# A change to a kernel

A Trainium2 kernel in raw Bass. Each change is traced through the code before it is run; then its result is given, and at the end why.

## The inputs

From the reference program:

~~~python
kernel_name = 'mk_xattn_ffn_d1_seqx_r4_6fd75a'
~~~

The reference program's inputs, by name, type and shape:

~~~text
x: float32 [1, 2048, 256]
ctx_1024: float32 [1, 1601, 256]
mask_BxS2_bk0: bool [1, 1601]
L0_xattn_ln_x_g: float32 [256]
L0_xattn_ln_x_b: float32 [256]
L0_xattn_ln_l_g: float32 [256]
L0_xattn_ln_l_b: float32 [256]
L0_xattn_q_gamma: float32 [64]
L0_xattn_k_gamma: float32 [64]
L0_xattn_W_q: float32 [256, 256]
L0_xattn_W_kv: float32 [256, 512]
L0_xattn_W_out: float32 [256, 256]
L0_xattn_b_out: float32 [256]
L0_ffn_w1: float32 [1024, 256]
L0_ffn_conv_w: float32 [1024, 1, 3]
L0_ffn_conv_b: float32 [1024]
L0_ffn_w2: float32 [256, 1024]
~~~

## The kernel

This version passes the check below. Parts that the changes do not touch are left out, as marked.

~~~python
from contextlib import ExitStack
import numpy as np
import concourse.bass as bass
from concourse import mybir
ALU = mybir.AluOpType
ACT = mybir.ActivationFunctionType
AX = mybir.AxisListType
F32 = mybir.dt.float32
F16 = mybir.dt.float16
BF16 = mybir.dt.bfloat16
I32 = mybir.dt.int32
# ... lines 12 to 17 stand in the diff
MASKED = -60000.0
SAFE = 78.0
SHIFT = -4.0
SHRINK = 1.0 - 0.75 / 256.0
class Chain:
    def __init__(self, engine, sem, before=0, passed=None):
        self.engine, self.sem, self.before, self.n, self.passed = engine, sem, before, 0, passed
    def __call__(self, instruction):
        self.n += 1
        instruction.then_inc(self.sem, 1)
        self.engine.wait_ge(self.sem, self.before + self.n)
        if self.passed is not None:
            self.engine.sem_inc(self.passed, 1)
# ... lines 31 to 35 left out
):
    S, D = x.shape[1], x.shape[2]
# ... lines 38 to 40 left out
    H = INNER // DH
    HID = w1.shape[0]
    T = S // P
    KD = D // P
    J = HID // P
# ... lines 46 to 49 left out
    NT = 2 * (XP + CP)
    QUAD = 4
# ... lines 52 to 54 left out
    NCH = S // CHUNK
    SUB = CHUNK // P
    VW = 2 * DH + 1
# ... lines 58 to 65 stand in the diff
    crow = ctx_in.rearrange("a s d -> (a s) d")
    es = ExitStack()
    with es:
        def sb(name, shape, dt):
            return es.enter_context(nc.sbuf_tensor(name, shape, dt))
        def sem(name):
            return es.enter_context(nc.semaphore(name))
        sc = [es.enter_context(nc.psum_tensor(f"sc{i}", [P, 2, 512], F32)) for i in range(2)]
        heads = es.enter_context(nc.psum_tensor("heads", [P, 2, 512], F32))
        bx = es.enter_context(nc.psum_tensor("bx", [P, 512], F32))
        by = es.enter_context(nc.psum_tensor("by", [P, 512], F32))
        bank = [sc[0][:, 0, :], sc[0][:, 1, :], sc[1][:, 0, :], sc[1][:, 1, :], heads[:, 0, :], heads[:, 1, :], bx[:, :], by[:, :]]
        xs = sb("xs", [P, NT, D], F32)
# ... lines 79 to 90 left out
        w1t = sb("w1t", [P, KD, HID], F16)
        w2t = sb("w2t", [P, J, D], F16)
        ident = sb("ident", [P, P], F32)
        ident16 = sb("ident16", [P, P], F16)
        ones = sb("ones", [P, P], F32)
# ... lines 96 to 99 left out
        cw = sb("cw", [P, J, 3], F32)
        cb = sb("cb", [P, J], F32)
# ... lines 102 to 106 left out
        wmean = sb("wmean", [P, 4], F32)
        st = sb("st", [P, 2, 6], F32)
        mv = sb("mv", [P, 2, 2], F32)
        rs = sb("rs", [P, 4, 2], F32)
        ss = sb("ss", [P, 3, 2 * 2 * H], F32)
        rec = sb("rec", [P, 2, SUB], F32)
        fst = sb("fst", [P, 2, 6], F32)
# ... lines 114 to 120 stand in the diff
            at[0] += words
            assert at[0] <= arena.shape[1]
            return arena[:, at[0] - words:at[0]]
        wqkv = view(KD * 3 * INNER).rearrange("p (k n) -> p k n", k=KD)
        z = view(2 * D).rearrange("p (t d) -> p t d", t=2)
# ... lines 126 to 134 left out
        xd = view(KD * 2 * (S + 2) // 2).bitcast(F16).rearrange("p (k e c) -> p k e c", k=KD, e=2)
# ... lines 136 to 140 left out
        kqs = prob[:, 0, 0, :].bitcast(F16).rearrange("p (e c) -> p e c", e=2)
        mqs = prob[:, 0, 1, :]
        mrow = strip[:, :]
        shrow = strip[:, :].bitcast(F16).rearrange("p (h c) -> p h c", h=H)
        w1raw = xs[:, T + J:T + 2 * J, :].rearrange("p j d -> p (j d)")
# ... lines 146 to 160 stand in the diff
            count_ready scale_ready limit_ready max_ps max_step max_taken qst_ready kq_ready shift_col shift_ps
            shift_ready mrow_ready mcol_ps kb_ready stats_step rstd_step rstd_ready z_ready zt_ready
            lnt_ready proj_ready raw_ready vhi_ready vlo_ready sq_ready ss_ready rms_ready qkn_ready
# ... lines 164 to 172 stand in the diff
        scores_ready = [sem(f"scores_ready{j}") for j in range(QUAD)]
        exp_done = [sem(f"exp_done{j}") for j in range(QUAD)]
# ... lines 175 to 177 left out
        stored = [sem(f"stored{i}") for i in range(2)]
        block = es.enter_context(nc.Block())
        pq = bank[0].rearrange("p (t g c) -> p t g c", t=2, g=HP)
        zt = bank[1].rearrange("p (k t c) -> p k t c", k=KD, t=2)
# ... lines 182 to 195 stand in the diff
        def quads_of(engine):
            engine.wait_ge(s["count_ready"], 1)
            return engine.value_load(counti[64:65, 0:1], min_val=1, max_val=CP // 2) + XP // 2
        def unsafe(engine):
            engine.wait_ge(s["limit_ready"], 1)
            return engine.value_load(counti[64:65, 1:2], min_val=0, max_val=1)
        def projections(engine, turn):
# ... lines 203 to 214 left out
            with engine.If(nq > XP // 2 + 1):
                with engine.Fori(XP // 2, nq - 1) as n:
                    turn(n * 2, 0, C, C, C, C)
                    turn(n * 2 + 1, 1, C, C, C, C)
# ... lines 219 to 234 stand in the diff
            sp.dma_start(wqkv[:, :, 0:INNER], w_q.rearrange("(k p) n -> p k n", p=P)).then_inc(s["w_proj"], 16)
            sp.dma_start(wqkv[:, :, INNER:3 * INNER], w_kv.rearrange("(k p) n -> p k n", p=P)).then_inc(s["w_proj"], 16)
            for n in range(1, XP):
                sp.dma_start(xs[:, 2 * n:2 * n + 2, :], xt[:, 2 * n:2 * n + 2, :]).then_inc(d_x[n], 16)
# ... lines 239 to 246 left out
            sp.dma_start(xs[0:CREST, T + 2 * CFULL, :], crow[0:CREST, :]).then_inc(d_c[CFULL], 16)
            sp.dma_start(wout[:, :, :], w_out.rearrange("(k p) n -> p k n", p=P)).then_inc(s["w_rest"], 16)
            with nc.allow_non_contiguous_dma(reason="a few hundred numbers, one per partition"):
                sp.dma_start(cw[:, :, :], conv_w.rearrange("(j p) a t -> p j (a t)", p=P)).then_inc(s["w_rest"], 16)
                sp.dma_start(cb[:, :], conv_b.rearrange("(j p) -> p j", p=P)).then_inc(s["w_rest"], 16)
                sp.dma_start(bout[:, :], b_out.rearrange("(a d) -> a d", a=1).to_broadcast([P, D])).then_inc(s["w_rest"], 16)
            for d in d_x + d_c:
                sp.wait_ge(d, 16)
                sp.sem_inc(s["pairs_in"], 1)
            nq = quads_of(sp)
            def stage_keys(g, n, i, first=False):
                for pr in range(2):
                    if not first:
                        wait(sp, scores_ready[2 * pr + 1], n)
                        sp.sem_inc(s["passed"], 1)
                    sp.dma_start(kst[:, pr, :, :, :], kk[:, g, bass.ds(i * QUAD + 2 * pr, 2), :, :]).then_inc(k_staged[pr], 16)
# ... lines 263 to 272 left out
            sp.sem_inc(s["passed"], 1)
            sp.wait_ge(s["z_ready"], nq * 2 + 1)
            sp.sem_inc(s["passed"], 1)
            sp.dma_start(w1raw.rearrange("p (j d) -> p j d", j=J), w1.rearrange("(j p) d -> p j d", p=P)).then_inc(s["w_ffn"], 16)
            sp.dma_start(w2raw.rearrange("p (k n) -> p k n", k=KD), w2.rearrange("(k p) n -> p k n", p=P)).then_inc(s["w_ffn"], 16)
# ... lines 278 to 284 left out
            with sp.Fori(1, nq) as i:
                stage_keys(0, nq * ((NCH - 1) * HP) + i, i)
# ... lines 287 to 303 stand in the diff
            g.memset(ident[:], 0.0).then_inc(s["ident_ready"], 1)
            pool.wait_ge(s["ident_ready"], 1)
            g.affine_select(out=ident[:], in_=ident[:], compare_op=ALU.not_equal, fill=1.0, base=0,
                            pattern=[[-1, P]], channel_multiplier=1).then_inc(s["ident_ready"], 1)
            pool.wait_ge(s["ident_ready"], 2)
            g.tensor_copy(ident16[:], ident[:]).then_inc(s["ident_ready"], 1)
# ... lines 310 to 316 stand in the diff
                pool.sem_inc(s["passed"], 1)
                step = Chain(pool, s["rstd_step"], n * 6, s["passed"])
                step(g.tensor_scalar(rs[:, 0, :], mv[:, :, 1], LN_EPS, None, ALU.add))
                dst = 3 if kind == "context" else 1
                step(g.tensor_tensor(rs[:, dst, :], rs[:, 0, :], halves[:, 0:2], ALU.pow))
                if kind == "latent":
# ... lines 323 to 326 left out
                    g.tensor_tensor(rs[:, 3, :], rs[:, 2, :], rs[:, 1, :], ALU.mult).then_inc(s["rstd_ready"], 1)
                else:
                    pool.sem_inc(s["rstd_step"], 4)
                    pool.sem_inc(s["rstd_ready"], 1)
# ... lines 331 to 335 left out
            def turn(i, par, a, b, c, d):
                if a:
                    norm_scale(i + 3, a)
                if c:
                    heads_scale(i + 1, 0 if c == "latent" else H)
            nq = projections(pool, turn)
            def copy_heads(b):
                wait(pool, "ot_ps", b)
                g.tensor_copy(ost, att[:, bass.ds(b * 2, 2), :]).then_inc(s["ost_ready"], 1)
            def prep_scale(b):
                pool.wait_ge(s["prep_step"], 4 * b + 4)
                pool.sem_inc(s["passed"], 1)
                step = Chain(pool, s["rstd2_step"], b, s["passed"])
                step(g.tensor_scalar(frs[:, 0, :], fmv[:, :, 1], LN_EPS, None, ALU.add))
                g.tensor_tensor(frs[:, 1, :], frs[:, 0, :], halves[:, 0:2], ALU.pow).then_inc(s["rstd2_ready"], 1)
            def add_bias(b):
                xb = xs[:, bass.ds(b * 2, 2), :]
                g.tensor_tensor(xb, xb, bout[:, :].rearrange("p (a d) -> p a d", a=1).to_broadcast([P, 2, D]), ALU.add).then_inc(s["xb_ready"], 1)
# ... lines 354 to 357 left out
            with pool.Fori(0, NCH - 1) as c:
                for hp in range(HP):
                    b = c * HP + hp
                    if hp == 0:
                        pool.wait_ge(s["heads_done"], c * HP + HP)
# ... lines 363 to 394 stand in the diff
            e.memset(xs[:, T + 2 * CFULL:NT, :], 0.0)
            e.memset(mu8[64:65, :], 0).then_inc(s["zero_ready"], 1)
# ... lines 397 to 402 left out
            def count_context():
                dve.wait_ge(s["mask_in"], 16 * (CFULL + 1))
                step = Chain(dve, s["count_step"], 1)
# ... lines 406 to 410 left out
                e.tensor_scalar(mrow[64:65, T * P:NT * P], mu8[64:65, :], -MASKED, MASKED + SHIFT,
                                ALU.mult, ALU.add).then_inc(s["mrow_ready"], 1)
            def key_bias():
                dve.wait_ge(s["mcol_ps"], 1)
                e.tensor_copy(kb[:, T:NT], bx[:, 0:NT - T]).then_inc(s["kb_ready"], 1)
            def gamma_product():
                dve.wait_ge(s["w_norm"], 16 * 10)
                step = Chain(dve, s["scale_ready"], 0)
# ... lines 419 to 434 left out
                dve.sem_inc(s["passed"], 1)
# ... lines 436 to 439 left out
                    dve.sem_inc(s["passed"], 1)
# ... lines 441 to 448 left out
            def squares(n, g0):
                wait(dve, "sq_ready", n + 1)
                step = Chain(dve, s["ss_ready"], 2 * n)
# ... lines 452 to 478 left out
            def turn(i, par, a, b, c, d):
# ... lines 480 to 513 left out
                                dve.sem_inc(s["passed"], 1)
# ... lines 515 to 529 left out
            def weights_summed(n):
                dve.wait_ge(s["w_ffn"], 32)
                half = (w1raw, w2raw)[n // 2][:, n % 2 * (HID * D // P // 2):(n % 2 + 1) * (HID * D // P // 2)]
# ... lines 533 to 544 left out
            def weights_mean():
                dve.wait_ge(s["wsum_ps"], 1)
                step = Chain(dve, s["wmean_step"], 0)
                step(e.tensor_reduce(wmean[:, 2:4], bx[:, 0:4].rearrange("p (w n) -> p w n", w=2), AX.X, ALU.add))
                step(e.tensor_scalar(wmean[:, 0:2], wmean[:, 2:4], 1.0 / (HID * D), QUANT_EPS, ALU.mult, ALU.max))
                e.reciprocal(wmean[:, 2:4], wmean[:, 0:2]).then_inc(s["wmean_ready"], 2)
                dve.wait_ge(s["w_rest"], 64)
                e.tensor_scalar(cw[:, :, :], cw[:, :, :], wmean[:, 0:1], None, ALU.mult)
            def remainder(n, j):
                dve.wait_ge(exp_done[j], n + 1)
                e.scalar_tensor_tensor(out=rest[:, j, :, :], in0=prob[:, j, :, :], scalar=SHRINK, in1=probh[:, j, :, :],
                                       op0=ALU.mult, op1=ALU.subtract).then_inc(rest_ready[j], 1)
# ... lines 557 to 560 left out
            def sums_inverted(v):
                dve.wait_ge(s["out_ready"], v + 1)
                e.reciprocal(rec[:, :, :], wide[:, :, :, DH]).then_inc(s["rec_step"], 1)
            def heads_weighed(v, c, hp):
                dst = att[:, bass.ds(c * SUB, SUB), hp * 2 * DH:(hp + 1) * 2 * DH].rearrange("p s (e d) -> p e s d", e=2)
                dve.wait_ge(s["rec_step"], v + 1)
                dve.sem_inc(s["passed"], 1)
# ... lines 568 to 571 left out
            def first_quad(n, v, c, hp):
                remainder(n, 0)
                sums_inverted(v)
# ... lines 575 to 585 stand in the diff
                return xs[:, bass.ds(b * 2 + t, 1), :].rearrange("p a d -> p (a d)")
            def add_attention(b):
                dve.wait_ge(s["y_ps"], b + 1)
                e.tensor_tensor(pair_of_tiles(b), rows_bank(b)[1].rearrange("p (t d) -> p t d", t=2), pair_of_tiles(b), ALU.add).then_inc(s["x1_ready"], 1)
            def row_stats(b):
                dve.wait_ge(s["x1_ready"], b + 1)
                dve.sem_inc(s["passed"], 1)
                for t in range(2):
                    e.bn_stats(fst[:, t, :], tile_of(b, t)).then_inc(s["prep_step"], 1)
            def row_moments(b):
                dve.wait_ge(s["prep_step"], 4 * b + 2)
                dve.sem_inc(s["passed"], 1)
                for t in range(2):
                    e.bn_aggr(fmv[:, t, :], fst[:, t, :]).then_inc(s["prep_step"], 1)
            def row_normed(b):
                dve.wait_ge(s["rstd2_ready"], b + 1)
                dve.sem_inc(s["passed"], 1)
                for t in range(2):
                    last = e.tensor_scalar(y[:, t, :], tile_of(b, t), fmv[:, t, 0:1], frs[:, 1, t:t + 1], ALU.subtract, ALU.mult)
                last.then_inc(s["row_step"], 1)
            def row_largest(b):
                dve.wait_ge(s["row_step"], 7 * b + 1)
                e.tensor_reduce(fq[:, 0, :], y, AX.X, ALU.max, apply_absolute_value=True).then_inc(s["row_step"], 1)
            def row_scale(b):
                dve.wait_ge(s["row_step"], 7 * b + 2)
                e.tensor_scalar(fq[:, 1, :], fq[:, 0, :], QUANT_EPS, 1.0 / 127.0, ALU.max, ALU.mult).then_inc(s["row_step"], 1)
            def row_inverse(b):
                dve.wait_ge(s["row_step"], 7 * b + 3)
                e.reciprocal(fq[:, 2, :], fq[:, 1, :]).then_inc(s["row_step"], 1)
            def row_rounded(b):
                dve.wait_ge(s["row_step"], 7 * b + 4)
                dve.sem_inc(s["passed"], 1)
                for t in range(2):
                    last = e.tensor_scalar(y[:, t, :], y[:, t, :], fq[:, 2, t:t + 1], ROUND, ALU.mult, ALU.add)
                last.then_inc(s["row_step"], 1)
            def row_scaled_back(b):
                dve.wait_ge(s["row_step"], 7 * b + 5)
                dve.sem_inc(s["passed"], 1)
                for t in range(2):
                    last = e.tensor_scalar(y[:, t, :], y[:, t, :], ROUND, fq[:, 1, t:t + 1], ALU.subtract, ALU.mult)
                last.then_inc(s["row_step"], 1)
            def row_high(b):
                dve.wait_ge(s["row_step"], 7 * b + 6)
                wait(dve, "xd_ps", b)
                e.tensor_copy(dq16[:, 0, :, :], y).then_inc(s["row_step"], 1)
            def row_low(b):
                dve.wait_ge(s["row_step"], 7 * b + 7)
                e.tensor_tensor(dq16[:, 1, :, :], y, dq16[:, 0, :, :], ALU.subtract).then_inc(s["dq_ready"], 1)
# ... lines 634 to 657 left out
            with dve.Fori(0, NCH - 1) as c:
                for hp in range(HP):
# ... lines 660 to 679 left out
                    row_high(b)
                    row_low(b)
                    for j in range(1, QUAD):
                        remainder(first + nq - 1, j)
# ... lines 684 to 772 stand in the diff
            with nc.allow_non_contiguous_dma(reason="a few hundred numbers, one per partition"):
                for i, (gain, bias) in enumerate(((ln_l_g, ln_l_b), (ln_x_g, ln_x_b))):
                    act.dma_start(lng[:, i, :, 0], gain.rearrange("(k p) -> p k", p=P)).then_inc(s["w_norm"], 16)
                    act.dma_start(lng[:, i, :, 1], bias.rearrange("(k p) -> p k", p=P)).then_inc(s["w_norm"], 16)
# ... lines 777 to 781 left out
            act.wait_ge(s["consts"], 1)
# ... lines 783 to 789 left out
            def gains(n, kind):
                wait(act, "zt_ready", n + 1)
                wait(act, "proj_ready", n)
                for k in range(KD):
                    last = a_.activation(lnt[:, k, :, :], zt[:, k, :, :], ACT.Identity,
                                         scale=lng[:, kind, k, 0:1], bias=lng[:, kind, k, 1:2])
# ... lines 796 to 809 left out
            def turn(i, par, a, b, c, d):
                if d:
                    k_high(i)
                if d == "latent":
                    q_high(i)
                if b:
                    g0 = 0 if b == "latent" else H
                    wait(act, "qkn_ready", i + 1)
                    evacuate(i + 2, g0, par)
                    square(i + 2, g0, par)
                    v_high(i + 2)
                if a:
                    gains(i + 3, 0 if a == "latent" else 1)
                if isinstance(i, int) and i == -1:
                    act.wait_ge(s["scale_ready"], 2)
# ... lines 825 to 832 left out
                act.sem_inc(s["passed"], 1)
# ... lines 834 to 837 left out
            def heads_t(b):
                act.wait_ge(s["ot_ps"], b + 1)
                a_.activation(ot.rearrange("p t k c -> p (t k c)"), rows_bank(b)[0], ACT.Copy).then_inc(s["ot_ready"], 1)
            def rows_t(b):
                act.wait_ge(s["xd_ps"], b + 1)
                for t in range(2):
                    last = a_.activation(xd[:, :, :, bass.ds(b * 2 * P + t * P + 1, P)],
                                         rows_bank(b)[0].bitcast(F16).rearrange("p (t k e c) -> p t k e c", t=2, k=KD, e=2)[:, t, :, :, :], ACT.Copy)
                last.then_inc(s["xd_ready"], 1)
# ... lines 847 to 857 left out
            with act.Fori(0, NCH - 1) as c:
                for hp in range(HP):
# ... lines 860 to 862 left out
                    for j in range(QUAD):
                        exponential(first + 1, 1, j)
                        if j == 1:
                            heads_t(b)
# ... lines 867 to 915 stand in the diff
                wait(pe, "lnt_ready", n)
                for k in range(KD):
                    for t in range(2):
                        last = t_.transpose(zt[:, k, t, :], z[:, t, k * P:(k + 1) * P], ident[:, :])
# ... lines 920 to 950 left out
            def turn(i, par, a, b, c, d):
                if d:
                    transpose_qk(i, d)
                if b:
                    project(i + 2, b)
                if a:
                    transpose_z(i + 3)
                if isinstance(i, int) and i == XP - 3:
                    mask_columns()
# ... lines 960 to 964 left out
            def transpose_weights(w):
# ... lines 966 to 969 left out
                for j in range(J):
                    for k in range(KD):
                        if w == 0:
                            half, col, src = k, j, j * D + k * P
                        else:
                            half, col, src = j // 4, (j % 4) * KD + k, k * HID + j * P
# ... lines 976 to 982 left out
                pe.sem_inc(s["passed"], 1)
                pe.wait_ge(s["vlo_ready"], nq * 2)
                pe.sem_inc(s["passed"], 1)
# ... lines 986 to 991 left out
                        pe.sem_inc(s["passed"], 1)
# ... lines 993 to 997 left out
                                pe.sem_inc(s["passed"], 1)
# ... lines 999 to 1007 left out
                    pe.sem_inc(s["passed"], 1)
                if j % 2 == 0:
                    pe.wait_ge(k_staged[j // 2], n * 16 + 16)
                    pe.sem_inc(s["passed"], 1)
                wait(pe, exp_done[(j + 2) % QUAD], n + j // 2)
                pe.sem_inc(s["passed"], 1)
# ... lines 1014 to 1023 left out
            def values(hp, n, i, j, first, last_tile):
                pe.wait_ge(rest_ready[j], n + 1)
                for eh in range(2):
                    row = vt[:, bass.ds(i * (QUAD * H) + j * H + hp * 2 + eh, 1), :].rearrange("p a n -> p (a n)")
# ... lines 1028 to 1050 left out
            def transpose_heads(b):
                pe.wait_ge(s["ost_ready"], b + 1)
                if not isinstance(b, int) or b < NB - 2:
                    wait(pe, "xd_ready", b)
                for t in range(2):
                    for k in range(KD):
                        last = t_.transpose(rows_bank(b)[0][:, (t * KD + k) * P:(t * KD + k + 1) * P], ost[:, t, k * P:(k + 1) * P], ident[:, :])
                last.then_inc(s["ot_ps"], 1)
            def out_project(b):
                pe.wait_ge(s["ot_ready"], b + 1)
                wait(pe, "x1_ready", b)
                for t in range(2):
                    for k in range(KD):
                        last = t_.matmul(rows_bank(b)[1][:, t * D:(t + 1) * D], ot[:, t, k, :], wout[:, k, :], start=(k == 0), stop=(k == KD - 1))
# ... lines 1065 to 1072 stand in the diff
                            at_ = ((t * KD + k) * 2 + w) * P
                            last = t_.transpose(rows_bank(b)[0].bitcast(F16)[:, at_:at_ + P], dq16[:, w, t, k * P:(k + 1) * P], ident16[:, :])
                last.then_inc(s["xd_ps"], 1)
# ... lines 1076 to 1110 left out
                largest_scores()
                attention(True)
# ... lines 1113 to 1177 stand in the diff
def kernel(**inputs):
    import numpy as np
# ... lines 1180 to 1192 left out
~~~

## The check

Each version is built for the chip and then run in the instruction-level simulator with its race detector on. The run must end, and the outputs must be finite and agree with the reference within bounds. A version can fail by a data race, a semaphore race, a deadlock, NaN or inf, wrong values, a read of memory that it has not written, or a refusal by the build. The simulator fills memory that was never written with NaN and refuses most reads of bytes that still belong to an earlier tile. The race detector takes semaphore waits and drains, with what follows from them, as order. Queue order serves between TensorE's matmuls and transposes, except in the row-tile case below; on another engine it does not order a compute instruction's write after an earlier compute instruction's read, whatever the distance. It also counts as data races, when nothing orders them, two engines on one PSUM bank and 32-partition quadrant, reads included; two matmuls from different row tiles of one tiling mode into one bank and quadrant; and two Pool instructions in which different Q7 cores both read or both write the same 16 partitions, the cores being counted from each operand's start partition. A wait on an engine's compute instruction covers its earlier compute instructions. Most reads of SBUF or PSUM bytes last written under another tensor's name are refused, padding included.

## Change 1, to the kernel above

~~~diff
--- before.py
+++ after.py
@@ -12,6 +12,8 @@
 U8 = mybir.dt.uint8
 P = 128
 ROUND = 12582912.0
+HALF_AT = 1536.0
+ROUND_HALF = ROUND + float(np.array([HALF_AT], np.float16).view(np.uint16)[0])
 LN_EPS = 1e-5
 RMS_EPS = 1e-8
 QUANT_EPS = 1e-5
@@ -58,8 +60,9 @@
     BT = 2
     BC = BT * P
     NB = T // BT
-    JR = 2
-    ROUNDS = J // JR
+    FB = 4 * P
+    NF = S // FB
+    FT = FB // P
     assert CREST <= P and H == 4 and KD == 2 and DH == 64 and NT == 2 * T and XP == CP == 8 and SUB == H
     xt = x.rearrange("a (t p) d -> p (a t) d", p=P)
     outt = out.rearrange("a (t p) d -> p (a t) d", p=P)
@@ -114,7 +117,9 @@
         fmv = sb("fmv", [P, 2, 2], F32)
         frs = sb("frs", [P, 2, 2], F32)
         fq = sb("fq", [P, 3, 2], F32)
-        fu = sb("fu", [P, 4, BT], F32)
+        fu = sb("fu", [P, 4, FT], F32)
+        edges = sb("edges", [P, J, 2], F32)
+        shifts = sb("shifts", [P, 2], F32)
         arena = sb("arena", [P, 11268], F32)
         at = [0]
         def view(words):
@@ -146,15 +151,10 @@
         w2raw = cbuf[:, 0:KD * HID]
         wq16 = [cbuf[:, KD * HID:KD * HID + J * D // 2].bitcast(F16), w1raw[:, 0:J * D // 2].bitcast(F16)]
         kkf = kk[:, :, :, :, :].rearrange("p g t e c -> p (g t e c)").bitcast(F32)
-        ct = [kkf[:, n * J * BC:(n + 1) * J * BC].rearrange("p (j c) -> p j c", j=J) for n in range(2)]
-        u = [kkf[:, (2 + n) * J * BC:(3 + n) * J * BC].rearrange("p (j c) -> p j c", j=J) for n in range(2)]
+        ct = [kkf[:, n * J * FB:(n + 1) * J * FB].rearrange("p (j c) -> p j c", j=J) for n in range(2)]
         qf = qq[:, :, :, :].rearrange("p e g s -> p (e g s)").bitcast(F32)
-        rt = [qf[:, n * JR * BC:(n + 1) * JR * BC].rearrange("p (j c) -> p j c", j=JR) for n in range(ROUNDS)]
-        uq = qf[:, J * BC:J * BC + J * BC // 2].bitcast(F16).rearrange("p (j c) -> p j c", j=J)
-        after_uq = J * BC + J * BC // 2
-        umx = qf[:, after_uq:after_uq + BC]
-        diag = qf[:, after_uq + BC:after_uq + 2 * BC]
-        bs = qf[:, after_uq + 2 * BC:after_uq + 3 * BC]
+        uf = [qf[:, n * HID:(n + 1) * HID] for n in range(2)]
+        uq = [qf[:, 2 * HID + n * HID // 2:2 * HID + (n + 1) * HID // 2].bitcast(F16) for n in range(2)]
         ores = [cbuf[:, (2 + n) * BT * D:(3 + n) * BT * D].rearrange("p (t d) -> p t d", t=BT) for n in range(2)]
         probh = arena[:, 0:QUAD * 2 * CHUNK].bitcast(BF16).rearrange("p (k e c two) -> p k e c two", k=QUAD, e=2, two=2)[:, :, :, :, 1]
         names = """w_norm w_rest w_proj mask_in w_ffn pairs_in ident_ready consts zero_ready count_step
@@ -164,9 +164,8 @@
             qkt_ready kh_ready kl_ready qh_ready ql_ready wabs_ready wsum_ps wmean_step
             wmean_ready wround_ready wclip_ready wq_ready wt_ps wt_ready out_ready rec_step
             heads_done ost_ready ot_ps ot_ready y_ps xb_ready x1_ready prep_step rstd2_step
-            rstd2_ready dq_ready xd_ps xd_ready h_ps tap_ready left_ready ct_ready tanh_ready
-            u_ready row_step umax_ready umt_ps bs_ready scaled_ready diag_step diag_ready scale_ps
-            uq_ready o_ps res_ready edge_done passed""".split()
+            rstd2_ready dq_ready xd_ps xd_ready h_ps edge_ps center_ready left_ready taps_done edge_step edge_done
+            u_ready row_step ut_ps scale_step scale_back uscale_ready uf_ready uqt_ps uq_ready o_ps res_ready pad_done passed""".split()
         s = {n: sem(n) for n in names}
         d_x = [sem(f"x_in{i}") for i in range(XP)]
         d_c = [sem(f"c_in{i}") for i in range(CFULL + 1)]
@@ -182,14 +181,13 @@
         pqk = [bank[2], bank[3]]
         pv = bank[4].rearrange("p (t h d) -> p t h d", t=2, h=H)
         pk = bank[5].rearrange("p (t g c) -> p t g c", t=2, g=HP)
-        bh = [[bank[0], bank[1]], [bank[2], bank[3]]]
-        row_banks = [(bx[:, :], by[:, :]), (bank[4], bank[5])]
+        hb = [bank[2], bank[3], bank[6]]
+        ut = [sc[0][:, :, :].rearrange("p b c -> p (b c)"), heads[:, :, :].rearrange("p b c -> p (b c)")]
+        uqt = [t[:, 0:512].bitcast(F16) for t in ut]
+        ob, eb = bank[7][:, 0:D], bank[7][:, D:D + 2 * J].rearrange("p (j e) -> p j e", e=2)
+        row_banks = [(bx[:, :], by[:, :]), (bank[0], bank[1]), (bank[4], bank[5])]
         def rows_bank(b):
-            return row_banks[isinstance(b, int) and b >= NB - 2]
-        def last_rows(m):
-            return NB - 2 + m + 2 if isinstance(m, int) and m < 0 else None
-        def rows_ending(m):
-            return last_rows(m - 1) if isinstance(m, int) and m > -2 else None
+            return row_banks[max(0, b - NB + 3) if isinstance(b, int) else 0]
         def wait(engine, name, value):
             if not isinstance(value, int) or value > 0:
                 engine.wait_ge(s[name] if isinstance(name, str) else name, value)
@@ -219,16 +217,6 @@
             turn(nq * 2 - 2, 0, None, None, C, C)
             turn(nq * 2 - 1, 1, None, None, None, C)
             return nq
-        def blocks(engine, turn):
-            turn(-2, 0, True, False, False)
-            turn(-1, 1, True, True, False)
-            turn(0, 0, True, True, True)
-            turn(1, 1, True, True, True)
-            with engine.Fori(0, NB // 2 - 2) as i:
-                turn(i * 2 + 2, 0, True, True, True)
-                turn(i * 2 + 3, 1, True, True, True)
-            turn(NB - 2, 0, False, True, True)
-            turn(NB - 1, 1, False, False, True)
         @block.sync
         def _(sp):
             sp.dma_start(xs[:, 0:2, :], xt[:, 0:2, :]).then_inc(d_x[0], 16)
@@ -287,17 +275,11 @@
             stage_keys(1, nq * ((NCH - 1) * HP + 1), 0)
             with sp.Fori(1, nq) as i:
                 stage_keys(1, nq * ((NCH - 1) * HP + 1) + i, i)
-            sp.sem_inc(stored[1], 16)
-            sp.sem_inc(s["res_ready"], 1)
-            def store(n, par):
-                sp.wait_ge(s["res_ready"], n + 2)
-                sp.sem_inc(s["passed"], 1)
-                sp.dma_start(outt[:, bass.ds(n * BT, BT), :], ores[par]).then_inc(stored[par], 16)
-            with sp.Fori(0, NB // 2) as i:
-                store(i * 2, 0)
-                store(i * 2 + 1, 1)
-            sp.wait_ge(stored[0], 16 * NB // 2)
-            sp.wait_ge(stored[1], 16 * NB // 2 + 16)
+            for n in range(NB):
+                sp.wait_ge(s["res_ready"], n * BT + BT)
+                sp.dma_start(outt[:, n * BT:(n + 1) * BT, :], ores[n % 2]).then_inc(stored[n % 2], 16)
+            for par in range(2):
+                sp.wait_ge(stored[par], 16 * (NB // 2))
         @block.gpsimd
         def _(pool):
             g = nc.gpsimd
@@ -310,7 +292,9 @@
             g.memset(halves[:], -0.5).then_inc(s["consts"], 1)
             g.memset(ones[:], 1.0).then_inc(s["consts"], 1)
             g.memset(one16[:], 1.0).then_inc(s["consts"], 1)
-            pool.wait_ge(s["consts"], 3)
+            g.memset(shifts[:, 0:1], ROUND_HALF).then_inc(s["consts"], 1)
+            g.memset(shifts[:, 1:2], -HALF_AT).then_inc(s["consts"], 1)
+            pool.wait_ge(s["consts"], 5)
             def norm_scale(n, kind):
                 wait(pool, "stats_step", 4 * n + 4)
                 wait(pool, "z_ready", n)
@@ -363,32 +347,9 @@
                     copy_heads(b)
                     prep_scale(b)
             pool.wait_ge(s["heads_done"], NCH * HP)
-            def add_right(n, par, r):
-                pool.wait_ge(s["left_ready"], n * ROUNDS + r + 1)
-                part = ct[par][:, r * JR:(r + 1) * JR, :]
-                g.tensor_tensor(part, part, rt[r], ALU.add).then_inc(s["ct_ready"], 1)
-            def scaled(m, par):
-                pool.wait_ge(s["bs_ready"], m + 1)
-                g.tensor_tensor(u[par], u[par], bs.rearrange("p (a c) -> p a c", a=1).to_broadcast([P, J, BC]),
-                                ALU.mult).then_inc(s["scaled_ready"], 1)
-            def turn(m, par, a, b, c):
-                row = last_rows(m)
-                if row == NB - 2:
-                    copy_heads(row)
-                if a:
-                    add_right(m + 2, par, 0)
-                if a:
-                    add_right(m + 2, par, 1)
-                if row:
-                    prep_scale(row)
-                if row == NB - 2:
-                    copy_heads(row + 1)
-                if c and not (isinstance(m, int) and m == NB - 1):
-                    scaled(m, par)
-                if a:
-                    add_right(m + 2, par, 2)
-                    add_right(m + 2, par, 3)
-            blocks(pool, turn)
+            for row in range(NB - 2, NB):
+                copy_heads(row)
+                prep_scale(row)
         @block.vector
         def _(dve):
             e = nc.vector
@@ -575,11 +536,6 @@
                 heads_weighed(v, c, hp)
                 for j in range(1, QUAD):
                     remainder(n, j)
-            def tile_at(n, t):
-                before = xs[:, :, :].rearrange("p t d -> p (t d)")
-                if isinstance(n, int):
-                    return before[:, (n - BT + t) * D:(n - BT + t + 1) * D]
-                return before[:, bass.ds(n * D - (BT - t) * D, D)]
             def pair_of_tiles(b):
                 return xs[:, bass.ds(b * 2, 2), :]
             def tile_of(b, t):
@@ -684,89 +640,68 @@
             sums_inverted(NCH * HP - 1)
             heads_weighed(NCH * HP - 1, NCH - 1, HP - 1)
             e.memset(xd[:, :, :, 0:1], 0.0)
-            e.memset(xd[:, :, :, S + 1:S + 2], 0.0).then_inc(s["edge_done"], 1)
-            def left(n, par, r):
-                dve.wait_ge(s["tap_ready"], n * ROUNDS + r + 1)
-                for j in range(JR):
-                    jj = r * JR + j
-                    last = e.scalar_tensor_tensor(out=ct[par][:, jj, :], in0=bh[r % 2][j][:, 0:BC], scalar=cw[:, jj, 0:1],
-                                                  in1=ct[par][:, jj, :], op0=ALU.mult, op1=ALU.add)
-                last.then_inc(s["left_ready"], 1)
-            def largest(m, par):
-                dve.wait_ge(s["u_ready"], m + 1)
-                wait(dve, "umt_ps", m)
-                e.tensor_reduce(umx, u[par].rearrange("p j c -> p c j"), AX.X, ALU.max,
-                                apply_absolute_value=True).then_inc(s["umax_ready"], 1)
-            def scales(m):
-                dve.wait_ge(s["umt_ps"], m + 1)
-                step = Chain(dve, s["diag_step"], 3 * m)
-                step(e.tensor_reduce(fu[:, 0, :], bx[:, 0:BC].rearrange("p (t c) -> p t c", t=BT), AX.X, ALU.max))
-                step(e.tensor_scalar(fu[:, 1, :], fu[:, 0, :], 0.5, QUANT_EPS, ALU.mult, ALU.max))
-                step(e.reciprocal(fu[:, 2, :], fu[:, 1, :]))
-                for t in range(BT):
-                    last = e.tensor_scalar(diag[:, t * P:(t + 1) * P], ident[:, :], fu[:, 2, t:t + 1], 0.5 * 127.0, ALU.mult, ALU.mult)
-                last.then_inc(s["diag_ready"], 1)
-            def silu(n, par):
-                dve.wait_ge(s["tanh_ready"], n + 1)
-                e.scalar_tensor_tensor(out=u[par], in0=u[par], scalar=1.0, in1=ct[par],
-                                       op0=ALU.add, op1=ALU.mult).then_inc(s["u_ready"], 1)
-            def rounded(n, par):
-                dve.wait_ge(s["scaled_ready"], n)
-                dve.wait_ge(s["res_ready"], n)
-                e.tensor_scalar(fu[:, 3, :], fu[:, 1, :], wmean[:, 1:2], 1.0 / 127.0, ALU.mult, ALU.mult)
-                e.tensor_scalar(uq, u[par], ROUND, ROUND, ALU.add, ALU.subtract).then_inc(s["uq_ready"], 1)
-            def result(n, par):
-                dve.wait_ge(s["o_ps"], n)
-                dve.wait_ge(s["uq_ready"], n)
-                dve.wait_ge(stored[par], (n >> 1) * 16)
-                for t in range(BT):
-                    last = e.scalar_tensor_tensor(out=ores[par][:, t, :], in0=by[:, t * D:(t + 1) * D], scalar=fu[:, 3, t:t + 1],
-                                                  in1=tile_at(n * BT, t), op0=ALU.mult, op1=ALU.add)
-                last.then_inc(s["res_ready"], 1)
-            def turn(m, par, a, b, c):
-                lag = c and (not isinstance(m, int) or m > 0)
-                if a:
-                    left(m + 2, par, 0)
-                final = isinstance(m, int) and m == NB - 1
-                if lag and not final:
-                    rounded(m, 1 - par)
-                if c:
-                    largest(m, par)
-                if final:
-                    rounded(m, 1 - par)
-                if a:
-                    left(m + 2, par, 1)
-                if c:
-                    scales(m)
-                row = last_rows(m)
-                if row:
-                    add_attention(row)
-                    row_stats(row)
-                    row_moments(row)
-                if a:
-                    left(m + 2, par, 2)
-                if b:
-                    silu(m + 1, 1 - par)
-                if a:
-                    left(m + 2, par, 3)
-                if row:
-                    row_normed(row)
-                    row_largest(row)
-                    row_scale(row)
-                    row_inverse(row)
-                    row_rounded(row)
-                    row_scaled_back(row)
-                    row_high(row)
-                    row_low(row)
-                if final:
-                    dve.wait_ge(s["scale_ps"], m + 1)
-                    e.tensor_tensor(u[par], u[par], bx[:, BC:2 * BC].rearrange("p (a c) -> p a c", a=1).to_broadcast([P, J, BC]),
-                                    ALU.mult).then_inc(s["scaled_ready"], 1)
-                if lag:
-                    result(m, 1 - par)
-            blocks(dve, turn)
-            rounded(NB, 1)
-            result(NB, 1)
+            e.memset(xd[:, :, :, S + 1:S + 2], 0.0).then_inc(s["pad_done"], 1)
+            def outer_taps(n, j0):
+                for j in range(j0, j0 + 2):
+                    dve.wait_ge(s["center_ready"], n * J + j + 1)
+                    c = ct[n % 2][:, j, 1:FB]
+                    e.scalar_tensor_tensor(out=c, in0=hb[(n * J + j) % 3][:, 0:FB - 1], scalar=cw[:, j, 0:1], in1=c,
+                                           op0=ALU.mult, op1=ALU.add).then_inc(s["left_ready"], 1)
+                for j in range(j0, j0 + 2):
+                    dve.wait_ge(s["left_ready"], n * J + j + 1)
+                    c = ct[n % 2][:, j, 0:FB - 1]
+                    e.scalar_tensor_tensor(out=c, in0=hb[(n * J + j) % 3][:, 1:FB], scalar=cw[:, j, 2:3], in1=c,
+                                           op0=ALU.mult, op1=ALU.add).then_inc(s["taps_done"], 1)
+            def edge_taps(n, half):
+                js = slice(half * J // 2, (half + 1) * J // 2)
+                dve.wait_ge(s["edge_ps"], n + 1)
+                e.tensor_tensor(edges[:, js, :], eb[:, js, :], cw[:, js, 0:3:2], ALU.mult).then_inc(s["edge_step"], 1)
+                dve.wait_ge(s["edge_step"], 2 * n + half + 1)
+                dve.wait_ge(s["taps_done"], n * J + (half + 1) * J // 2)
+                c = ct[n % 2][:, js, 0:FB:FB - 1]
+                e.tensor_tensor(c, c, edges[:, js, :], ALU.add).then_inc(s["edge_done"], 1)
+            def largest(n, t):
+                m = n * FT + t
+                dve.wait_ge(s["ut_ps"], m + 1)
+                e.tensor_reduce(fu[:, 0, t:t + 1], ut[t % 2], AX.X, ALU.max, apply_absolute_value=True).then_inc(s["scale_step"], 1)
+                dve.wait_ge(s["scale_step"], 2 * m + 1)
+                e.tensor_scalar(fu[:, 1, t:t + 1], fu[:, 0, t:t + 1], QUANT_EPS, 1.0 / 127.0, ALU.max, ALU.mult).then_inc(s["scale_step"], 1)
+                dve.wait_ge(s["scale_step"], 2 * m + 2)
+                e.reciprocal(fu[:, 2, t:t + 1], fu[:, 1, t:t + 1]).then_inc(s["uscale_ready"], 1)
+            def result(n, t):
+                m = n * FT + t
+                e.tensor_tensor(fu[:, 3, t:t + 1], fu[:, 1, t:t + 1], wmean[:, 1:2], ALU.mult).then_inc(s["scale_back"], 1)
+                dve.wait_ge(s["scale_back"], m + 1)
+                dve.wait_ge(s["o_ps"], m + 1)
+                wait(dve, stored[m // BT % 2], m // BT // 2 * 16)
+                e.scalar_tensor_tensor(out=ores[m // BT % 2][:, m % BT, :], in0=ob, scalar=fu[:, 3, t:t + 1], in1=xs[:, m, :],
+                                       op0=ALU.mult, op1=ALU.add).then_inc(s["res_ready"], 1)
+            def row_begun(b):
+                add_attention(b)
+                row_stats(b)
+                row_moments(b)
+            def row_quantized(b):
+                row_normed(b)
+                row_largest(b)
+                row_scale(b)
+                row_inverse(b)
+                row_rounded(b)
+                row_scaled_back(b)
+                row_high(b)
+                row_low(b)
+            for n in range(NF + 1):
+                for k in range(FT):
+                    if n < NF:
+                        outer_taps(n, 2 * k)
+                        if k % 2:
+                            edge_taps(n, k // 2)
+                    if n == 0:
+                        (row_quantized if k % 2 else row_begun)(NB - 2 + k // 2)
+                    else:
+                        largest(n - 1, k)
+                        if n > 1 or k > 0:
+                            result(n - 1 - (k == 0), (k - 1) % FT)
+            result(NF - 1, FT - 1)
         @block.scalar
         def _(act):
             a_ = nc.scalar
@@ -867,49 +802,51 @@
                     with act.Fori(2, nq) as i:
                         exponentials(first + i, i)
                     rows_t(b)
-            def taps(m, par, r):
-                n = m + 2
-                act.wait_ge(s["h_ps"], n * ROUNDS + r + 1)
-                if r == 0:
-                    wait(act, "u_ready", m + 1)
-                wait(act, "ct_ready", m * ROUNDS + ROUNDS + 1 + r)
-                for j in range(JR):
-                    jj = r * JR + j
-                    a_.activation(ct[par][:, jj, :], bh[r % 2][j][:, 1:BC + 1], ACT.Identity, scale=cw[:, jj, 1:2], bias=cb[:, jj:jj + 1])
-                    last = a_.activation(rt[r][:, j, :], bh[r % 2][j][:, 2:BC + 2], ACT.Copy, scale=cw[:, jj, 2:3])
-                last.then_inc(s["tap_ready"], 1)
-            def tanh(m, par):
-                act.wait_ge(s["ct_ready"], m * ROUNDS + 2 * ROUNDS)
-                wait(act, "uq_ready", m)
-                a_.activation(u[par], ct[par], ACT.Tanh, scale=0.5).then_inc(s["tanh_ready"], 1)
-            def broadcast(m):
-                act.wait_ge(s["scale_ps"], m + 1)
-                wait(act, "scaled_ready", m)
-                a_.activation(bs, bx[:, BC:2 * BC], ACT.Copy).then_inc(s["bs_ready"], 1)
-            def turn(m, par, a, b, c):
-                row = last_rows(m)
-                if a:
-                    taps(m, par, 0)
-                if row:
-                    heads_t(row)
-                if a:
-                    taps(m, par, 1)
-                if rows_ending(m):
-                    rows_t(rows_ending(m))
-                if b:
-                    tanh(m, 1 - par)
-                if a:
-                    taps(m, par, 2)
-                if c and not (isinstance(m, int) and m == NB - 1):
-                    broadcast(m)
-                if a:
-                    taps(m, par, 3)
-            blocks(act, turn)
+            def center(n, j):
+                act.wait_ge(s["h_ps"], n * J + j + 1)
+                if n > 1:
+                    act.wait_ge(s["ut_ps"], (n - 1) * FT)
+                a_.activation(ct[n % 2][:, j, :], hb[(n * J + j) % 3], ACT.Identity, scale=cw[:, j, 1:2],
+                              bias=cb[:, j:j + 1]).then_inc(s["center_ready"], 1)
+            def silu(n, half):
+                act.wait_ge(s["edge_done"], 2 * n + half + 1)
+                c = ct[n % 2][:, half * J // 2:(half + 1) * J // 2, :]
+                a_.activation(c, c, ACT.Silu).then_inc(s["u_ready"], 1)
+            def quantize(n, t):
+                m = n * FT + t
+                act.wait_ge(s["uscale_ready"], m + 1)
+                wait(act, "uqt_ps", m - 1)
+                a_.activation(uf[t % 2], ut[t % 2], ACT.Identity, scale=fu[:, 2, t:t + 1], bias=shifts[:, 0:1]).then_inc(s["uf_ready"], 1)
+            def whole(n, t):
+                m = n * FT + t
+                act.wait_ge(s["uqt_ps"], m + 1)
+                wait(act, "o_ps", m - 1)
+                a_.activation(uq[t % 2], uqt[t % 2], ACT.Identity, bias=shifts[:, 1:2]).then_inc(s["uq_ready"], 1)
+            center(0, 0)
+            center(0, 1)
+            for n in range(NF + 1):
+                if n > 0:
+                    silu(n - 1, 1)
+                    if n > 1:
+                        whole(n - 2, FT - 1)
+                for k in range(FT):
+                    if k == 2 and n < NF:
+                        silu(n, 0)
+                    for j in range(2 * k + 2, 2 * k + 4):
+                        if n + j // J < NF:
+                            center(n + j // J, j % J)
+                    if n == 0:
+                        (rows_t if k % 2 else heads_t)(NB - 2 + k // 2)
+                    else:
+                        if k > 0:
+                            whole(n - 1, k - 1)
+                        quantize(n - 1, k)
+            whole(NF - 1, FT - 1)
         @block.tensor
         def _(pe):
             t_ = nc.tensor
             pe.wait_ge(s["ident_ready"], 3)
-            pe.wait_ge(s["consts"], 3)
+            pe.wait_ge(s["consts"], 5)
             pe.wait_ge(s["w_proj"], 32)
             def transpose_z(n):
                 wait(pe, "z_ready", n + 1)
@@ -1065,8 +1002,6 @@
                 last.then_inc(s["y_ps"], 1)
             def transpose_rows(b):
                 pe.wait_ge(s["dq_ready"], b + 1)
-                if isinstance(b, int) and b >= NB - 2:
-                    pe.wait_ge(s["xd_ready"], b)
                 for t in range(2):
                     for k in range(KD):
                         for w in range(2):
@@ -1113,65 +1048,76 @@
             with pe.Else():
                 attention(False)
             pe.wait_ge(s["xd_ready"], NB - 2)
-            pe.wait_ge(s["edge_done"], 1)
+            pe.wait_ge(s["pad_done"], 1)
             pe.wait_ge(s["heads_done"], NCH * HP)
-            def hidden(m, r):
-                n = m + 2
-                if not isinstance(m, int) or m > 0:
-                    pe.wait_ge(s["xd_ready"], NB)
-                wait(pe, "left_ready", m * ROUNDS + 2 * ROUNDS - 1 + r)
-                for j in range(JR):
-                    jj = r * JR + j
+            def hidden(n, j):
+                m = n * J + j
+                pe.wait_ge(s["xd_ready"], min(NB - 2, 2 * n + 2) if n < NF - 1 else NB)
+                wait(pe, "taps_done", m - 2)
+                q = 0
+                for k in range(KD):
+                    for w in range(2):
+                        last = t_.matmul(hb[m % 3], w1t[:, k, j * P:(j + 1) * P], xd[:, k, w, n * FB + 1:n * FB + 1 + FB],
+                                         start=(q == 0), stop=(q == 3))
+                        q += 1
+                last.then_inc(s["h_ps"], 1)
+            def hidden_edges(n):
+                pe.wait_ge(s["xd_ready"], min(NB, 2 * n + 3))
+                wait(pe, "edge_step", 2 * n)
+                for j in range(J):
                     q = 0
                     for k in range(KD):
                         for w in range(2):
-                            last = t_.matmul(bh[r % 2][j][:, 0:BC + 2], w1t[:, k, jj * P:(jj + 1) * P],
-                                             xd[:, k, w, bass.ds(n * BC, BC + 2)], start=(q == 0), stop=(q == 3))
+                            last = t_.matmul(eb[:, j, :], w1t[:, k, j * P:(j + 1) * P], xd[:, k, w, n * FB:n * FB + FB + 2:FB + 1],
+                                             start=(q == 0), stop=(q == 3))
                             q += 1
-                last.then_inc(s["h_ps"], 1)
+                last.then_inc(s["edge_ps"], 1)
+            def tokens_first(n, t):
+                m = n * FT + t
+                pe.wait_ge(s["u_ready"], 2 * n + 2)
+                wait(pe, "uq_ready", m - 1)
+                for j in range(J):
+                    last = t_.transpose(ut[t % 2][:, j * P:(j + 1) * P], ct[n % 2][:, j, t * P:(t + 1) * P], ident[:, :])
+                last.then_inc(s["ut_ps"], 1)
+            def hidden_first(n, t):
+                m = n * FT + t
+                pe.wait_ge(s["uf_ready"], m + 1)
+                for j in range(J):
+                    last = t_.transpose(uqt[t % 2][:, j * P:(j + 1) * P], uf[t % 2].bitcast(F16)[:, 2 * j * P:2 * (j + 1) * P:2], ident16[:, :])
+                last.then_inc(s["uqt_ps"], 1)
             def second_product(n, t):
-                pe.wait_ge(s["uq_ready"], n)
+                m = n * FT + t
+                pe.wait_ge(s["uq_ready"], m + 1)
+                wait(pe, "res_ready", m)
                 for j in range(J):
-                    last = t_.matmul(by[:, t * D:(t + 1) * D], uq[:, j, t * P:(t + 1) * P], w2t[:, j, :],
-                                     start=(j == 0), stop=(j == J - 1))
-                if t == BT - 1:
-                    last.then_inc(s["o_ps"], 1)
-            def turn(m, par, a, b, c):
-                lag = c and (not isinstance(m, int) or m > 0)
-                row = last_rows(m)
-                if a:
-                    hidden(m, 0)
-                if row:
-                    transpose_heads(row)
-                if a:
-                    hidden(m, 1)
-                if row:
-                    out_project(row)
-                if rows_ending(m):
-                    transpose_rows(rows_ending(m))
-                if a:
-                    hidden(m, 2)
-                final = isinstance(m, int) and m == NB - 1
-                if lag and not final:
-                    second_product(m, 0)
-                if c:
-                    pe.wait_ge(s["umax_ready"], m + 1)
-                    wait(pe, "bs_ready", m)
-                    for t in range(BT):
-                        last = t_.transpose(bx[:, t * P:(t + 1) * P], umx[:, t * P:(t + 1) * P], ident[:, :])
-                    last.then_inc(s["umt_ps"], 1)
-                if final:
-                    second_product(m, 0)
-                if a:
-                    hidden(m, 3)
-                if c:
-                    pe.wait_ge(s["diag_ready"], m + 1)
-                    t_.matmul(bx[:, BC:2 * BC], ones[:, :], diag, start=True, stop=True).then_inc(s["scale_ps"], 1)
-                if lag:
-                    second_product(m, 1)
-            blocks(pe, turn)
-            second_product(NB, 0)
-            second_product(NB, 1)
+                    last = t_.matmul(ob, uq[t % 2][:, j * P:(j + 1) * P], w2t[:, j, :], start=(j == 0), stop=(j == J - 1))
+                last.then_inc(s["o_ps"], 1)
+            hidden(0, 0)
+            hidden(0, 1)
+            hidden(0, 2)
+            for n in range(NF + 1):
+                for k in range(FT):
+                    if n == 0:
+                        (out_project if k % 2 else transpose_heads)(NB - 2 + k // 2)
+                        if k == 2:
+                            transpose_rows(NB - 2)
+                    else:
+                        tokens_first(n - 1, k)
+                        if k > 0:
+                            hidden_first(n - 1, k - 1)
+                    for j in range(2 * k + 3, 2 * k + 5):
+                        if n + j // J < NF:
+                            hidden(n + j // J, j % J)
+                        if j == 3 and n < NF:
+                            hidden_edges(n)
+                    if n > 0:
+                        if k > 0:
+                            second_product(n - 1, k - 1)
+                if n == 0:
+                    transpose_rows(NB - 1)
+                else:
+                    hidden_first(n - 1, FT - 1)
+                    second_product(n - 1, FT - 1)
 _INS = ["x", "ctx_1024", "mask_BxS2_bk0", "L0_xattn_ln_x_g", "L0_xattn_ln_x_b", "L0_xattn_ln_l_g",
         "L0_xattn_ln_l_b", "L0_xattn_q_gamma", "L0_xattn_k_gamma", "L0_xattn_W_q", "L0_xattn_W_kv",
         "L0_xattn_W_out", "L0_xattn_b_out", "L0_ffn_w1", "L0_ffn_conv_w", "L0_ffn_conv_b", "L0_ffn_w2"]
~~~

### Trace

1. The hunks in the diff's order.
- Constants: `HALF_AT`, `ROUND_HALF` added.
- Sizes: `JR`, `ROUNDS` become `FB = 512`, `NF`, `FT = 4`.
- SBUF: `fu` widened; `edges` [P,J,2] and `shifts` [P,2] added.
- Views: `ct` in `kkf` holds J*FB; `uf`, `uq` in `qf`; `u`, `rt`, `umx`, `diag`, `bs` go.
- Semaphores: `edge_ps`, `center_ready`, `taps_done`, `edge_step`, `ut_ps`, `uqt_ps`, `uf_ready`, `pad_done` and others.
- PSUM: `hb` = banks 2, 3, 6; `ut` = banks 0-1 and 4-5; `ob` and `eb` both in bank 7; three `row_banks` pairs.
- `blocks` removed; SP stores unrolled; Pool memsets `shifts` and keeps only the last two rows; DVE, ACT and PE get a new unrolled feed-forward.

2. Sizes. `NT == 2 * T` and XP = CP = 8 give NT = 32, T = 16, S = 2048, so NB = 8, NF = 4. The old rounds `n * ROUNDS + r` with JR = 2, and `j // 4` against `w1raw`/`w2raw`, fit J = 8, HID = 1024. `ct` buffers are 8*512 = 4096 words each, 8192 together, the extent the old `ct` and `u` had (4*8*256). `uf`, `uq` take 2048 + 1024 = 3072 words; the old `qf` views reached 3072 + 768. They fit.

3. Number trick. fp16 1536.0 is 0x6600 = 26112. `ROUND_HALF` is 0x4B400000 + 26112, so its float bits are 0x4B406600. Adding v in -127..127 rounds v and leaves the low half as the fp16 of 1536 + v, spacing 1 between 1024 and 2048. `uf[t % 2].bitcast(F16)[:, 2*j*P:2*(j+1)*P:2]` picks the low halves, and `bias=shifts[:, 1:2]` takes 1536 off. Values hold. `shifts` is written by Pool under `consts`; ACT's opening `act.wait_ge(s["consts"], 1)` alone does not cover it, but ACT's later waits on PE work do, since PE waits for `consts` 5.

4. Does n = 0 hang? PE issues hidden 0, 1, 2 with no tap wait. At k=0 it does `transpose_heads(6)`, then hidden 3 (`taps_done` 1), edges 0, hidden 4 (2). DVE's first `outer_taps(0, 0)` needs `center_ready` 1 and 2, which ACT issues first. At k=1 `out_project(6)` needs `ot_ready` 7: ACT does `heads_t(6)` after centers 2 and 3, available once hidden 3 is done. DVE's `row_begun(6)` needs `y_ps` 7, then taps 2 and 3 release hidden 5 and 6. ACT `rows_t(6)` at k=1 waits for `xd_ps` 7, posted at PE k=2 after `transpose_heads(7)`; that needs `ost_ready` 8, for which Pool needs `prep_step` 28 from `row_moments(6)`. All progress. Row 7 goes the same way, and `transpose_rows(7)` follows `dq_ready` 8.

5. Does n = 1 hang? `tokens_first(0, 0)` needs `u_ready` 2, from ACT `silu(0, 1)` after `edge_done` 2. `largest(0, 0)` needs `ut_ps` 1, ACT `quantize(0, 0)` needs `uscale_ready` 1, `hidden_first(0, 0)` needs `uf_ready` 1, `whole(0, 0)` follows center(1, 5), whose `h_ps` 14 comes before `second_product(0, 0)` in PE's queue. `center(2, 0)` needs `ut_ps` 4, posted first thing at PE k=3. No cycle.

6. PSUM banks 2, 3, 6. `hidden` number m waits for `taps_done` m-2, so taps of m-3, the last user of `hb[m % 3]`, are over; each left tap waits for its `center_ready`. Bank 6 as `bx` was last read by `rows_t(5)`, covered by `xd_ready` 6. Closed.

7. PSUM banks 0-1 and 4-5. `tokens_first` m waits for `uq_ready` m-1, i.e. `whole` of m-2 finished with `uqt[t % 2]`; `largest` precedes `quantize` through `uscale_ready`; `hidden_first` follows `uf_ready`. Row 6 and 7 readers precede `silu(0, 1)` or `dq_ready` 8. Closed.

8. Bank 7 holds two things: `ob, eb = bank[7][:, 0:D], bank[7][:, D:D + 2 * J]`. PE writes `ob` in `second_product` and `eb` in `hidden_edges`; DVE reads `ob` in `result` and `eb` in `edge_taps`. Columns are disjoint, but the Trainium skill's page "PSUM — Partial Sum Buffer" says a TensorE write and a VectorE read in one bank and quadrant collide even at disjoint columns. Is each product ordered against the edge reads?

9. Take n=1, k=1. PE queue: `tokens_first(0, 1)`, `hidden_first(0, 0)`, `hidden(1, 5)`, `hidden(1, 6)`, `second_product(0, 0)`. Its waits: `taps_done` 11 and 12, `uf_ready` 1, `uq_ready` 1, and `wait(pe, "res_ready", m)` with m=0, which emits nothing. `taps_done` 12 is the tap of j=3. On DVE the next instruction after that tap is in `edge_taps(1, 0)`: `e.tensor_tensor(edges[:, js, :], eb[:, js, :], ...)`, which reads bank 7. `uq_ready` 1 comes from `whole(0, 0)`, behind center(1, 5), which needs `h_ps` 14 and, through it, only `taps_done` 11. `silu(1, 0)`, the ACT instruction that waits for `edge_done` 3, is at k=2. So no wait puts the `eb` read before the PE write to `ob`. In the other direction `edge_taps` waits only for `edge_ps` 2 and `taps_done` 12, never for `o_ps`. Unordered.

10. The mirror case: n=2, k=0. `hidden_edges(2)` waits for `xd_ready` and `edge_step` 4; before it `hidden(2, 3)` waits for `taps_done` 17. DVE's `result(0, 3)`, reading `ob`, stands after `outer_taps(2, 0)` and `largest(1, 0)`. `taps_done` 17 is the first of those taps, so `hidden_edges(2)` may write `eb` while `result(0, 3)` reads `ob`. `res_ready` 4 is awaited only later, in `second_product(1, 0)`. A second unordered pair.

11. Accumulation in bank 7: `start=True` in `hidden_edges` clears bits for the bank, but each product's eight matmuls run unbroken on PE, so sums stay right. The trouble is only access.

12. Remaining places. `edges` rewritten on DVE: the earlier read is covered by later `center_ready` waits that follow `silu`'s `edge_done` wait. `center(n)` over `ct[n % 2]` waits for `ut_ps` (n-1)*4, all reads of block n-2. `ores` reuse waits for `stored` at 16*(m//4). The stores wait for `res_ready` 2n+2. These close.

13. Weighing: no deadlock and sound arithmetic were found, while bank 7 is shared by PE writes and DVE reads with no semaphore between them, first at `second_product(0, 0)` against `edge_taps(1, 0)`, again at `hidden_edges(2)` against `result(0, 3)`. The missing order does not depend on timing. The forecast is a data race report, a PSUM bank conflict on bank 7.

Verdict before the run: it fails with a data race (chance of passing: 6 in 100).

### Result

The version failed with a data race.

~~~text
PsumBankConflict: PSUM bank conflict (core 0): PE WRITE(by) and the earlier DVE READ(by) both use PSUM bank 7, partitions 0-31, and nothing orders them: the earlier instruction is DVE instruction #522 and engine PE is only synchronized with DVE instructions through #521.
Prior Instruction I-2406 : DVE TensorTensor wait:S[edge_ps]>=2 out=[dt.float32@edges_set:[[16, 128], [1, 8]]] in=[dt.float32@by_set+256:[[512, 128], [1, 8]], dt.float32@cw_set:[[24, 128], [3, 4], [2, 2]]] op=AluOpType.mult  update:S[edge_step]++1
Current Instruction I-13126 :  PE Matmult wait:S[uq_ready]>=1 out=[dt.float32@by_set:[[512, 128], [1, 256]]] in=[dt.float16@w2t_set:[[2048, 128], [1, 256]], dt.float16@qq_set+4096:[[8192, 128], [1, 128]]] start_tensor_calc=True stop_tensor_calc=False tile_size=(128, 128) tile_position=(0, 0) 
~~~

## Trying a fix

Step 9 found it: DVE #522 is the `eb` read of `edge_taps(1, 0)`, while PE, writing `ob` in bank 7, is synchronized only through #521. Step 10's mirror needs mending too. PE must await `edge_step` before products and `res_ready` before edge matmuls, including `edge_taps(n, 1)` before product t=2.

~~~diff
--- before.py
+++ after.py
@@ -1065,4 +1065,5 @@
                 pe.wait_ge(s["xd_ready"], min(NB, 2 * n + 3))
                 wait(pe, "edge_step", 2 * n)
+                wait(pe, "res_ready", (n - 1) * FT)
                 for j in range(J):
                     q = 0
@@ -1090,4 +1091,5 @@
                 pe.wait_ge(s["uq_ready"], m + 1)
                 wait(pe, "res_ready", m)
+                pe.wait_ge(s["edge_step"], min(2 * n + 3 + t // 2, 2 * NF))
                 for j in range(J):
                     last = t_.matmul(ob, uq[t % 2][:, j * P:(j + 1) * P], w2t[:, j, :], start=(j == 0), stop=(j == J - 1))
~~~

Products t=0 and t=2 now follow the edge reads of the next block, and `hidden_edges` follows the last result of block n-2. In the other direction `edge_ps` and earlier `o_ps` waits serve. The new risk is deadlock: the awaited DVE instructions need only hidden products and transposes issued earlier on PE, and `min` caps the count at 8 for the last block. A fault hidden later in the run remains possible, but none was found. Chance of passing: 88 in 100.

The patched version passed the check.

The run confirms that no reported fault remains; it does not test each wait alone, and the patched version was not run on a chip. The patch cures the fault and gives up the overlap of `ob` and `eb` accesses. The `edge_step` wait could instead stand at the calls for t=0 and t=2. "need only hidden products and transposes" is false: earlier `result` calls also need `o_ps` from `second_product`.

## Why change 1 failed

The deciding rule is on the Trainium skill's page "PSUM — Partial Sum Buffer": a PE write and a DVE read in one bank and quadrant that run at the same time collide even at disjoint columns. Before the change the feed-forward kept only the second product in bank 7, and `rounded` awaited `res_ready` before it posted `uq_ready`. That page measured error status 1004 and wrong read data on trn2 when the streams overlap, so a run on a chip could go wrong too; this pair was not run there.

The trace in hindsight. Step 9 decided it and named the very pair in the message. Its list of PE waits leaves out `u_ready` 2 and `xd_ready` 4, neither of which orders the `eb` read of block 1. Its statement "`edge_taps` waits only for `edge_ps` 2 and `taps_done` 12" is false. It also waits for `edge_step` 3, though after the `eb` read, so the finding stands. Step 10's second pair recounts correctly but no message showed it; the patched version closes it with its `res_ready` wait. The trace did not name a third pair: `second_product(0, 2)` against the `eb` read of `edge_taps(1, 1)`, where PE had waited only for `taps_done` 16, the tap just before that read. The `t // 2` in the patch closes it. Step 2 inferred J = 8; the message's `cw` row of 24 words, J times 3, settles it, and offset 256 settles D. Steps 4 and 5, no hang, agree with the patched version's run, which ended.

To carry over. When a change places two PSUM views in one bank, one written by PE while DVE reads the other, list every write and read of the bank and find the wait, direct or through other engines, that orders each PE write against each DVE read in the same quadrant; a count posted by the DVE instruction just before the read does not cover it.
